# A change to a kernel

A Trainium2 kernel in raw Bass. Each change is traced through the code before it is run; then its result is given, and at the end why.

## The inputs

From the reference program:

~~~python
kernel_name = 'mk_vit_tower_d1_tok_img512_r4_0a3ec5'
~~~

The reference program's inputs, by name, type and shape:

~~~text
x: float32 [64, 3, 224, 224]
L0_tok_w: float32 [128, 768]
L0_tok_b: float32 [128]
L0_attn_Wq: float32 [512, 128]
L0_attn_Wkv: float32 [1024, 128]
L0_attn_Wo: float32 [128, 512]
L0_ffn_router_w: float32 [11, 128]
L0_ffn_W1: float32 [6, 128, 341]
L0_ffn_b1: float32 [6, 341]
L0_ffn_W2: float32 [6, 341, 128]
L0_ffn_b2: float32 [6, 128]
~~~

## The kernel

This version passes the check below. Parts that the changes do not touch are left out, as marked.

~~~python
import concourse.bass as bass
from concourse import mybir
from contextlib import ExitStack
P = 128
F32 = mybir.dt.float32
F32R = mybir.dt.float32r
U32 = mybir.dt.uint32
I32 = mybir.dt.int32
ALU = mybir.AluOpType
ACT = mybir.ActivationFunctionType
AX = mybir.AxisListType
IMAGES, CHANNELS, SIDE, PATCH = 64, 3, 224, 16
GRID = SIDE // PATCH
PLACES = GRID * GRID
D = 128
K_PATCH = CHANNELS * PATCH * PATCH
KT = K_PATCH // P
ROWS8 = P // PATCH
HEADS, DH = 8, 64
PAIRS = HEADS // 2
EXPERTS, FF, PARTS = 6, 341, 11
FT = -(-EXPERTS * FF // P)
FPAD = FT * P
FEW = EXPERTS // 2
FT_FEW = -(-FEW * FF // P)
EPS = 1e-5
MASKED = -1000000.0
TILES = PLACES * IMAGES // P
HALF_W = GRID // 2
CHUNKS = TILES // HALF_W
BODY = 2 * HALF_W
AHEAD = 3
PACK = AHEAD + 1
BEHIND = 2
START = BEHIND + 1
TURNS = (TILES - PACK - START) // BODY
HALVES = 2
IPAIRS = IMAGES // 2
PT = 2 * PLACES
HP = PLACES // 2
class Tile:
    def __init__(self, turn, k):
        self.turn, self.k = turn, k
    def plus(self, d):
        return Tile(self.turn, self.k + d)
    def count(self, per, extra):
        return self.turn * (per * BODY) + (per * self.k + extra)
    def looped(self):
        return not isinstance(self.turn, int)
    def real(self):
        return self.looped() or 0 <= self.k < TILES
def until(eng, sem, value):
    if not isinstance(value, int) or value > 0:
        eng.wait_ge(sem, value)
def steps(eng, step):
    for n in range(-PACK, START):
        step(Tile(0, n))
    with eng.Fori(0, TURNS) as turn:
        for n in range(START, START + BODY):
            step(Tile(turn, n))
    for n in range(START + TURNS * BODY, TILES + BEHIND):
        step(Tile(0, n))
class Pair:
    def __init__(self, turn, k):
        self.turn, self.k = turn, k
    def plus(self, d):
        return Pair(self.turn, self.k + d)
    def count(self, per, extra):
        return self.turn * (2 * per) + (per * self.k + extra)
    def number(self):
        return self.k if isinstance(self.turn, int) else None
    def first(self):
        return self.number() == 0
    def last(self):
        return self.number() == IPAIRS - 1
def pairs(eng, pair):
    for k in range(2):
        pair(Pair(0, k))
    with eng.Fori(0, (IPAIRS - 4) // 2) as turn:
        for k in range(2, 4):
            pair(Pair(turn, k))
    for k in range(IPAIRS - 2, IPAIRS):
        pair(Pair(0, k))
def build(nc, x, tok_w, tok_b, wq, wkv, wo, router_w, w1, b1, w2, b2, part_w, out):
    h1_dram = nc.dram_tensor("h1_dram", (IMAGES, PLACES, D), F32, kind="Internal").ap()
    ctx = ExitStack()
    with ctx:
        def sb(name, shape, dt=F32, at=ctx):
            return at.enter_context(nc.sbuf_tensor(name, shape, dt))
        def sem(name):
            return ctx.enter_context(nc.semaphore(name))
# ... lines 92 to 94 left out
        ident = sb("ident", [P, P])
# ... lines 96 to 101 left out
        eps = sb("eps", [P, 1])
        one = ExitStack()
# ... lines 104 to 118 left out
        h0 = sb("h0", [P, HALF_W, D], at=one)
        z = sb("z", [P, 2, D], at=one)
        zT = sb("zT", [P, HALF_W, P], at=one)
        zT_hi = sb("zT_hi", [P, 2, P], F32R, at=one)
        zT_lo = sb("zT_lo", [P, 2, P], F32R, at=one)
        kq = sb("kq", [P, HEADS, 2, P], at=one)
        vw = sb("vw", [P, 2, 2, PAIRS, D], at=one)
        sm = sb("sm", [P, 2, HEADS, IMAGES], at=one)
        pe_ = sb("pe_", [P, 2, HEADS, IMAGES], at=one)
        pT = sb("pT", [P, PAIRS, P], at=one)
        h1 = sb("h1", [P, 2, D], at=one)
        z2 = sb("z2", [P, 2, D], at=one)
        smax = sb("smax", [P, 2, HEADS], at=one)
        ssum = sb("ssum", [P, 2, HEADS], at=one)
        sinv = sb("sinv", [P, 2, HEADS], at=one)
        stats = sb("stats", [P, 2, 6], at=one)
        moments = sb("moments", [P, 2, 2], at=one)
        lnv = sb("lnv", [P, 2, 1], at=one)
        guess = sb("guess", [P, 2, 1], at=one)
        newt = sb("newt", [P, 2, 2], at=one)
        rstd = sb("rstd", [P, 2, 1], at=one)
        one.close()
        two = ExitStack()
        w1_hi = sb("w1_hi", [P, FPAD], F32R, at=two)
        w1_lo = sb("w1_lo", [P, FPAD], F32R, at=two)
        w2_hi = sb("w2_hi", [P, FT, D], F32R, at=two)
# ... lines 145 to 169 left out
        bank = [ctx.enter_context(nc.psum_tensor(f"bank{i}", [P, 512], F32)) for i in range(8)]
        xT_ps = bank[0:2]
        wide = bank[2:4]
        s_ps, t_ps, y_ps, h_ps = bank[4:8]
        tw_in, bias_in, attn_w_in, mlp_w_in = sem("tw_in"), sem("bias_in"), sem("attn_w_in"), sem("mlp_w_in")
        x_in = [sem("x_in0"), sem("x_in1")]
        consts, zeroed, prep_pe, prep_ev, prep_hi = \
            sem("consts"), sem("zeroed"), sem("prep_pe"), sem("prep_ev"), sem("prep_hi")
        packed = sem("packed")
        xT_ready, xT_done = sem("xT_ready"), sem("xT_done")
        proj_ready, h0_done = sem("proj_ready"), sem("h0_done")
        ln_vec = [sem("ln1_vec"), sem("ln2_vec")]
        ln_act = [sem("ln1_act"), sem("ln2_act")]
        z_ready, zT_ready, zT_done, zT_lo_done = \
            sem("z_ready"), sem("zT_ready"), sem("zT_done"), sem("zT_lo_done")
        kq_ready, kq_done = sem("kq_ready"), sem("kq_done")
        vw_ready, vw_done = sem("vw_ready"), sem("vw_done")
        s_ready, masked, max_done, shifted, exp_done, sum_done, inv_done, p_ready = \
            sem("s_ready"), sem("masked"), sem("max_done"), sem("shifted"), sem("exp_done"), \
            sem("sum_done"), sem("inv_done"), sem("p_ready")
        pT_ready, pT_done, pv_ready, h1_done = sem("pT_ready"), sem("pT_done"), sem("pv_ready"), sem("h1_done")
        h1_saved = [sem("h1_saved0"), sem("h1_saved1")]
        z2_ready, z2T_ready, z2T_done = sem("z2_ready"), sem("z2T_ready"), sem("z2T_done")
        route_vec, route_pe, route_act, route_pool = \
            sem("route_vec"), sem("route_pe"), sem("route_act"), sem("route_pool")
        w_hi_done, w_lo_done = sem("w_hi_done"), sem("w_lo_done")
        zp_hi_done, zp_ready = sem("zp_hi_done"), sem("zp_ready")
        up_ready, gelu_done, gw_hi_done, gw_ready, down_done = \
            sem("up_ready"), sem("gelu_done"), sem("gw_hi_done"), sem("gw_ready"), sem("down_done")
# ... lines 199 to 203 left out
        def load_x(eng, r, half):
            for a in range(2):
                src = x[:, :, bass.ds((2 * r + a) * PATCH, PATCH), half * HALF_W * PATCH:(half + 1) * HALF_W * PATCH]
                src = src.rearrange("b c y w -> b c y w")
                for c in range(CHANNELS):
                    eng.dma_start(xbuf[a * IMAGES:(a + 1) * IMAGES, half, c * PATCH:(c + 1) * PATCH, :],
                                  src[:, c, :, :]).then_inc(x_in[half], 16)
        X_DMAS = 2 * CHANNELS * 16
        def by_use(eng, mlp):
            used = eng.value_load(late_used[0:1, 0:1], min_val=0, max_val=1)
            with eng.If(used < 1):
                mlp(FT_FEW)
            with eng.Else():
                mlp(FT)
        @block.sync
        def _(sp):
            load_x(sp, 0, 0)
            load_x(sp, 0, 1)
            def save_h1(m):
                sp.wait_ge(h1_done, m.count(1, 1))
                r2 = m.k // GRID * 2
                w = m.k % GRID
                for a in range(2):
                    place = m.turn * (2 * GRID) + ((r2 + a) * GRID + w)
                    sp.dma_start(h1_dram[:, bass.ds(place, 1), :].rearrange("b o d -> b (o d)"),
                                 h1[a * IMAGES:(a + 1) * IMAGES, m.k % 2, :]).then_inc(h1_saved[m.k % 2], 16)
            def step(n):
                m = n.plus(AHEAD)
                if m.real() and m.k % HALF_W == HALF_W - 1 and (m.looped() or m.k + BODY < TILES):
                    sp.wait_ge(packed, m.count(1, 1))
                    load_x(sp, m.turn + (m.k // BODY + 1), m.k // HALF_W % 2)
                if n.plus(-1).real():
                    save_h1(n.plus(-1))
            steps(sp, step)
            for k in range(2):
                sp.wait_ge(h1_saved[k], 32 * TILES // 2)
            def load_h1(j):
                if j.number() not in (0, 1):
                    sp.wait_ge(o_done, j.count(1, -1))
                for b in range(2):
                    img = j.count(2, b)
                    sp.dma_start(h1_in[:, j.k % 2, 2 * b:2 * b + 2, :],
                                 h1_dram[bass.ds(img, 1), :, :].rearrange("o (p a) d -> (o p) a d", a=2)
                                 ).then_inc(h1_loaded[j.k % 2], 16)
            def save(j):
                sp.wait_ge(o_done, j.count(1, 1))
                for b in range(2):
                    img = j.count(2, b)
                    sp.dma_start(out[bass.ds(img, 1), :, :].rearrange("o (p a) d -> (o p) a d", a=2),
                                 o_sb[:, j.k % 2, 2 * b:2 * b + 2, :]).then_inc(o_saved[j.k % 2], 16)
            def pair(j):
                load_h1(j)
                if not j.first():
                    save(j.plus(-1))
                if j.last():
                    save(j)
# ... lines 260 to 263 left out
        def _(pool):
            pool.memset(ident[:, :], 0.0).then_inc(zeroed, 1)
            pool.memset(mask[:, :, :], 3.0e38).then_inc(zeroed, 1)
            pool.memset(eps[:, :], EPS).then_inc(consts, 1)
            pool.memset(b1_rows[:, :], 0.0).then_inc(zeroed, 1)
            pool.memset(w1_raw[:, EXPERTS * FF:FPAD], 0.0).then_inc(zeroed, 1)
# ... lines 270 to 279 left out
            def step(n):
                b = n.k % 2
                if n.real():
                    pool.wait_ge(max_done, n.count(1, 1))
                    pool.tensor_tensor(sm[:, b, :, :], sm[:, b, :, :],
                                       smax[:, b, :].unsqueeze(2).to_broadcast([P, HEADS, IMAGES]),
                                       ALU.subtract).then_inc(shifted, 1)
                if n.real():
                    pool.wait_ge(inv_done, n.count(1, 1))
                    pool.tensor_tensor(pe_[:, b, :, :], pe_[:, b, :, :],
                                       sinv[:, b, :].unsqueeze(2).to_broadcast([P, HEADS, IMAGES]),
                                       ALU.mult).then_inc(p_ready, 1)
            steps(pool, step)
            pool.wait_ge(z2T_done, TILES)
            for k in range(2):
                pool.wait_ge(h1_saved[k], 32 * TILES // 2)
            pool.memset(onehot[:, :], 1.0).then_inc(route_pool, 1)
            pool.iota(places[:, :], pattern=[[1, PARTS]], base=0, channel_multiplier=0,
# ... lines 298 to 308 left out
            def mlp(tiles):
                def weigh(j, t):
                    pool.wait_ge(gelu_done, j.count(tiles, t + 1))
                    if not (j.first() and t < 4):
                        pool.wait_ge(down_done, j.count(tiles, t - 3))
                    if t == 0:
                        pool.wait_ge(ewp_ready, j.count(1, 1))
                    pool.tensor_tensor(gw_hi[:, t % 4, :].rearrange("p (b s) -> p b s", b=2),
                                       g[:, t % 4, :].rearrange("p (b s) -> p b s", b=2),
                                       ewp[:, j.k % 2, t, :].unsqueeze(2).to_broadcast([P, 2, PLACES]),
                                       ALU.mult).then_inc(gw_hi_done, 1)
                def pair(j):
                    for t in range(tiles):
                        weigh(j, t)
# ... lines 323 to 326 left out
        def _(act):
            act.dma_start(tw_raw[:, :], tok_w).then_inc(tw_in, 16)
            act.dma_start(tok_bias[:, :], tok_b.partition_broadcast(P)).then_inc(bias_in, 16)
            for dst, src in ((wq_raw, wq), (wk_raw, wkv[0:HEADS * DH, :]), (wv_raw, wkv[HEADS * DH:2 * HEADS * DH, :])):
                act.dma_start(dst[:, :, :], src.rearrange("(t p) j -> p t j", p=P)).then_inc(attn_w_in, 16)
            act.dma_start(wo_raw[:, :], wo).then_inc(attn_w_in, 16)
            act.wait_ge(zeroed, 5)
# ... lines 334 to 347 left out
            for i in range(2):
                act.wait_ge(prep_pe, i + 1)
                act.activation(twT[:, 3 * i:3 * i + 3, :], bank[i][:, 0:3 * P].rearrange("p (k e) -> p k e", e=D),
                               ACT.Copy).then_inc(prep_ev, 1)
            for q in range(2):
                act.wait_ge(prep_pe, 4 + q)
                act.activation(qk_hi[:, q, :, :], bank[4 + q][:, :].rearrange("p (k e) -> p k e", e=D),
                               ACT.Copy, scale=DH ** -0.5).then_inc(prep_hi, 1)
            def log(m, which):
                act.wait_ge(ln_vec[which], m.count(5, 2))
                act.activation(lnv[:, which, :], moments[:, which, 1:2], ACT.Ln, bias=eps[:, 0:1]).then_inc(ln_act[which], 1)
            def exp(m, which):
                act.wait_ge(ln_act[which], m.count(2, 1))
                act.activation(guess[:, which, :], lnv[:, which, :], ACT.Exp, scale=-0.5).then_inc(ln_act[which], 1)
            def take_x(m, h):
                act.wait_ge(xT_ready, m.count(2, h + 1))
                until(act, proj_ready, m.count(1, 0))
                act.activation(xT[:, h, :, :], xT_ps[h][:, 0:3 * P].rearrange("p (k t) -> p k t", t=P),
                               ACT.Copy).then_inc(xT_done, 1)
            def take_vw(n, a):
                act.wait_ge(vw_ready, n.count(2, a + 1))
                if a == 0:
                    until(act, pv_ready, n.count(1, -1))
                act.activation(vw[:, n.k % 2, a, :, :], wide[a][:, :].rearrange("p (t f) -> p t f", f=D),
                               ACT.Copy).then_inc(vw_done, 1)
            def take_kq(m, i):
                act.wait_ge(kq_ready, m.count(2, i + 1))
                if i == 0:
                    until(act, s_ready, m.count(1, 0))
                act.activation(kq[:, 2 * i:2 * i + 2, :, :],
                               wide[i % 2][:, :].rearrange("p (h a t) -> p h a t", a=2, t=P),
                               ACT.Copy).then_inc(kq_done, 1)
            act.wait_ge(consts, 1)
            def step(n):
                emb, nrm, key, prev, last = n.plus(AHEAD), n.plus(2), n.plus(1), n.plus(-1), n.plus(-BEHIND)
                pair_due = n.k % 2 == 1 and key.real()
                if emb.real():
                    take_x(emb, 0)
                if last.real():
                    log(last, 1)
                if emb.real():
                    take_x(emb, 1)
                if last.real():
                    exp(last, 1)
                if n.real():
                    take_vw(n, 0)
                if nrm.real():
                    act.wait_ge(zT_ready, nrm.count(1, 1))
                    act.activation(zT_hi[:, nrm.k % 2, :], t_ps[:, 0:P], ACT.Copy)
                    act.activation(zT[:, nrm.k % HALF_W, :], t_ps[:, 0:P], ACT.Copy).then_inc(zT_done, 1)
                if n.real():
                    take_vw(n, 1)
                    act.wait_ge(shifted, n.count(1, 1))
                    until(act, pT_ready, n.count(1, -1))
                    act.activation(pe_[:, n.k % 2, :, :], sm[:, n.k % 2, :, :], ACT.Exp).then_inc(exp_done, 1)
                if prev.real():
                    act.wait_ge(pT_ready, prev.count(1, 1))
                    act.activation(pT[:, :, :], t_ps[:, :].rearrange("p (t q) -> p t q", q=P), ACT.Copy).then_inc(pT_done, 1)
                if pair_due:
                    take_kq(key, 0)
                if emb.real():
                    log(emb, 0)
                    exp(emb, 0)
                if pair_due:
                    for i in range(1, PAIRS):
                        take_kq(key, i)
                if last.real():
                    act.wait_ge(z2T_ready, last.count(1, 1))
                    w0 = last.turn * (2 * GRID) + (last.k // GRID * 2 * GRID + last.k % GRID)
                    for a in range(2):
                        act.activation(z2T[:, :, bass.ds(w0 + a * GRID, 1)].rearrange("p b o -> p (b o)"),
                                       h_ps[:, a * IMAGES:(a + 1) * IMAGES], ACT.Copy).then_inc(z2T_done, 1)
            steps(act, step)
            act.wait_ge(mlp_w_in, 8 * 16)
            act.wait_ge(p_ready, TILES)
            act.wait_ge(h1_saved[0], 32 * TILES // 2)
            act.wait_ge(h1_saved[1], 32 * TILES // 2)
            act.activation(w1_hi[:, :], w1_raw[:, :], ACT.Copy).then_inc(w_hi_done, 1)
            act.activation(w2_hi[:, :, :], w2_raw[:, :, :], ACT.Copy).then_inc(w_hi_done, 1)
            act.wait_ge(route_vec, 3)
            act.activation(gate[:, 1, 0:PARTS], gate[:, 0, 0:PARTS], ACT.Exp, bias=gate[:, 2, 8:9]).then_inc(route_act, 1)
            def mlp(tiles):
                def gelu(j, t):
                    act.wait_ge(up_ready, j.count(tiles, t + 1))
                    if not (j.first() and t < 4):
                        act.wait_ge(gw_ready, j.count(tiles, t - 3))
                    act.activation(g[:, t % 4, :], bank[t % 4][:, 0:PT], ACT.Gelu,
                                   bias=b1_col[:, t:t + 1]).then_inc(gelu_done, 1)
                def split_z(j):
                    until(act, up_ready, j.count(tiles, -tiles))
                    act.activation(zp_hi[:, j.k % 2, :],
                                   z2T[:, bass.ds(j.count(2, 0), 2), :].rearrange("p b t -> p (b t)"),
                                   ACT.Copy).then_inc(zp_hi_done, 1)
                def take_y(j):
                    act.wait_ge(down_done, j.count(tiles, tiles))
                    if not j.first():
                        act.wait_ge(o_ready, j.count(1, 0))
                    for b in range(2):
                        act.activation(yT[:, j.k % 2, b * PLACES:(b + 1) * PLACES],
                                       bank[4 + j.k % 2][:, b * PLACES:(b + 1) * PLACES], ACT.Identity,
                                       bias=b2p[:, j.k % 2, b:b + 1]).then_inc(yT_done, 1)
                def pair(j):
                    for t in range(tiles):
                        gelu(j, t)
                        if t == 1 and not j.last():
                            split_z(j.plus(1))
                        if t == 3 and not j.first():
                            take_y(j.plus(-1))
                    if j.last():
                        take_y(j)
                pairs(act, pair)
            act.activation(zp_hi[:, 0, :], z2T[:, 0:2, :].rearrange("p b t -> p (b t)"), ACT.Copy).then_inc(zp_hi_done, 1)
            act.wait_ge(route_vec, 19)
            act.wait_ge(late_known, 1)
            by_use(act, mlp)
        @block.tensor
        def _(pe):
            def mm3(o, a_hi, a_lo, b_hi, b_lo, start, stop):
                pe.matmul(o, a_hi, b_hi, start=start, stop=False)
                pe.matmul(o, a_lo, b_hi, start=False, stop=False)
                return pe.matmul(o, a_hi, b_lo, start=False, stop=stop)
# ... lines 469 to 490 left out
            pe.transpose(bank[3][:, 0:FT], b1_rows[:, :], ident[0:FT, 0:FT])
            pe.transpose(bank[3][:, 64:64 + PARTS], router_sb[:, :], ident[0:PARTS, 0:PARTS]).then_inc(prep_pe, 1)
            pe.wait_ge(prep_ev, 9)
            def turn_x(m, h):
                if h == 0:
                    pe.wait_ge(packed, m.count(1, 1))
                until(pe, xT_done, m.count(2, h - 1))
                for k in range(3):
                    row = (3 * h + k) * ROWS8
                    mm = pe.transpose(xT_ps[h][:, k * P:(k + 1) * P],
                                      patch[:, m.k % 2, row:row + ROWS8, :].rearrange("p r c -> p (r c)"), ident[:, :])
                mm.then_inc(xT_ready, 1)
            def project(m):
                pe.wait_ge(xT_done, m.count(2, 2))
                until(pe, z2T_done, m.count(2, -2 * 5))
                for k in range(KT):
                    h, kk = k // 3, k % 3
                    mm = pe.matmul(h_ps[:, 0:D], xT[:, h, kk, :], twT[:, k, :], start=(k == 0), stop=(k == KT - 1))
                mm.then_inc(proj_ready, 1)
            def turn_z(m):
                pe.wait_ge(z_ready, m.count(1, 1))
                until(pe, pT_done, m.count(1, -3))
                pe.transpose(t_ps[:, 0:P], z[:, m.k % 2, :], ident[:, :]).then_inc(zT_ready, 1)
            def keys(m, i):
                if i == 0:
                    pe.wait_ge(zT_lo_done, m.count(1, 2))
                if i < 2:
                    if m.looped() or m.k > 0:
                        pe.wait_ge(vw_done, m.count(2, i - 1))
                else:
                    pe.wait_ge(kq_done, m.count(2, i - 1))
                for q in range(2):
                    mm = mm3(wide[i % 2][:, q * 2 * P:(q + 1) * 2 * P], qk_hi[:, q, i, :], qk_lo[:, q, i, :],
                             zT_hi[:, :, :].rearrange("p a t -> p (a t)"), zT_lo[:, :, :].rearrange("p a t -> p (a t)"),
                             True, True)
                mm.then_inc(kq_ready, 1)
            def values(n, a):
                if n.k % 2 == 0:
                    pe.wait_ge(kq_done, n.count(2, a + 3))
                else:
                    pe.wait_ge(vw_done, n.count(2, a - 1))
                lhs = zT[:, n.k % HALF_W, a * IMAGES:(a + 1) * IMAGES]
                for q in range(2):
                    mm = pe.matmul(wide[a][q * IMAGES:(q + 1) * IMAGES, :], lhs, vo[:, q, :, :], start=True, stop=True)
                mm.then_inc(vw_ready, 1)
            def scores(n):
                pe.wait_ge(kq_done, n.count(2, 4 - n.k % 2 * 2))
                until(pe, masked, n.count(1, 0))
                for a in range(2):
                    t = slice(a * IMAGES, (a + 1) * IMAGES)
                    mm = pe.matmul(s_ps[t, :], zT[:, n.k % HALF_W, t], kq[:, :, n.k % 2, t], start=True, stop=True)
                mm.then_inc(s_ready, 1)
            def turn_p(m):
                pe.wait_ge(p_ready, m.count(1, 1))
                pe.wait_ge(zT_done, m.count(1, 4) if m.looped() else min(m.k + 4, TILES))
                for t in range(PAIRS):
                    mm = pe.transpose(t_ps[:, t * P:(t + 1) * P], pe_[:, m.k % 2, 2 * t:2 * t + 2, :].rearrange("p h k -> p (h k)"), ident[:, :])
                mm.then_inc(pT_ready, 1)
            def mix(m):
                pe.wait_ge(pT_done, m.count(1, 1))
                pe.wait_ge(vw_done, m.count(2, 2))
                until(pe, h1_done, m.count(1, 0))
                for t in range(PAIRS):
                    for a in range(2):
                        s = slice(a * IMAGES, (a + 1) * IMAGES)
                        mm = pe.matmul(y_ps[s, 0:D], pT[:, t, s], vw[:, m.k % 2, a, t, :],
                                       start=(t == 0), stop=(t == PAIRS - 1))
                mm.then_inc(pv_ready, 1)
            def turn_z2(m):
                pe.wait_ge(z2_ready, m.count(1, 1))
                h0_seen = m.count(1, 6) if m.looped() else min(m.k + 6, TILES)
                pe.wait_ge(h0_done, h0_seen)
                pe.transpose(h_ps[:, 0:P], z2[:, m.k % 2, :], ident[:, :]).then_inc(z2T_ready, 1)
            def step(n):
                emb, nrm, key, prev, last = n.plus(AHEAD), n.plus(2), n.plus(1), n.plus(-1), n.plus(-BEHIND)
                pair_due = n.k % 2 == 1 and key.real()
                if n.real():
                    scores(n)
                if emb.real():
                    turn_x(emb, 0)
                    turn_x(emb, 1)
                if n.real():
                    values(n, 0)
                if nrm.real():
                    turn_z(nrm)
                if n.real():
                    values(n, 1)
                if prev.real():
                    turn_p(prev)
                if emb.real():
                    project(emb)
                if pair_due:
                    keys(key, 0)
                    keys(key, 1)
                if prev.real():
                    mix(prev)
                if pair_due:
                    keys(key, 2)
                    keys(key, 3)
                if last.real():
                    turn_z2(last)
            steps(pe, step)
            pe.wait_ge(route_vec, 1)
            pe.wait_ge(z2T_done, 2 * TILES)
            pe.matmul(bank[6][0:IMAGES, 0:PARTS], zsum[:, :], routerT[:, :], start=True, stop=True).then_inc(route_pe, 1)
            pe.wait_ge(route_vec, 13)
            pe.transpose(bank[6][0:PARTS, 0:IMAGES], gate[:, 7, 0:PARTS], ident[0:IMAGES, 0:IMAGES]).then_inc(route_pe, 1)
            pe.wait_ge(route_vec, 14)
            pe.matmul(bank[6][0:EXPERTS, 0:IMAGES], part_sb[:, :], gateT[:, :], start=True, stop=True).then_inc(route_pe, 1)
# ... lines 600 to 609 left out
                def up(j, t):
                    if t == 0:
                        pe.wait_ge(zp_ready, j.count(1, 1))
                    if not (j.first() and t < 4):
                        pe.wait_ge(gelu_done, j.count(tiles, t - 3))
                    f = slice(t * P, (t + 1) * P)
                    mm3(bank[t % 4][:, 0:PT], w1_hi[:, f], w1_lo[:, f], zp_hi[:, j.k % 2, :], zp_lo[:, j.k % 2, :],
                        True, True).then_inc(up_ready, 1)
                def down(j, t):
                    pe.wait_ge(gw_ready, j.count(tiles, t + 1))
                    if t == 0 and j.number() not in (0, 1):
                        pe.wait_ge(yT_done, j.count(2, -2))
                    mm = mm3(bank[4 + j.k % 2][:, 0:PT], w2_hi[:, t, :], w2_lo[:, t, :], gw_hi[:, t % 4, :],
                             gw_lo[:, t % 4, :], t == 0, t == tiles - 1)
                    mm.then_inc(down_done, 1)
                    return mm
                def turn_y(j):
                    pe.wait_ge(yT_done, j.count(2, 2))
                    if not j.first():
                        pe.wait_ge(o_done, j.count(1, 0))
                    for b in range(2):
                        for a in range(2):
                            c = 2 * b + a
                            mm = pe.transpose(bank[6][0:HP, c * D:(c + 1) * D],
                                              yT[:, j.k % 2, b * PLACES + a:(b + 1) * PLACES:2], ident[:, :])
                    mm.then_inc(o_ready, 1)
# ... lines 636 to 638 left out
                def pair(j):
                    for t in range(tiles):
                        if t + lead < tiles:
                            up(j, t + lead)
                        elif not j.last():
                            up(j.plus(1), t + lead - tiles)
                        down(j, t)
                        if t == 5 and not j.first():
                            turn_y(j.plus(-1))
                    if j.last():
                        turn_y(j)
# ... lines 650 to 654 left out
        def _(dve):
            dve.wait_ge(prep_pe, 3)
            dve.tensor_copy(woT[:, :, :], bank[2][:, :].rearrange("p (t f) -> p t f", f=D)).then_inc(prep_ev, 1)
            for q in range(2):
                dve.wait_ge(prep_hi, 1 + q)
                dve.scalar_tensor_tensor(out=qk_lo[:, q, :, :], in0=bank[4 + q][:, :].rearrange("p (k e) -> p k e", e=D),
                                         scalar=DH ** -0.5, in1=qk_hi[:, q, :, :].bitcast(F32), op0=ALU.mult,
                                         op1=ALU.subtract).then_inc(prep_ev, 1)
            for q in range(2):
                dve.wait_ge(prep_pe, 6 + q)
                dve.tensor_copy(vo[:, q, :, :], bank[6 + q][:, :].rearrange("p (t f) -> p t f", f=D)).then_inc(prep_ev, 1)
            dve.wait_ge(prep_pe, 8)
            dve.tensor_copy(b1_col[:, :], bank[3][:, 0:FT]).then_inc(prep_ev, 1)
            dve.tensor_copy(routerT[:, :], bank[3][:, 64:64 + PARTS]).then_inc(prep_ev, 1)
            dve.wait_ge(bias_in, 16)
            dve.wait_ge(consts, 4)
            def stats_of(which, src):
                dve.bn_stats(stats[:, which, :], src).then_inc(ln_vec[which], 1)
            def moments_of(which):
                dve.bn_aggr(moments[:, which, :], stats[:, which, :]).then_inc(ln_vec[which], 1)
            def norm_apply(m, which, src, dst, done):
                y = guess[:, which, 0:1]
                dve.wait_ge(ln_act[which], m.count(2, 2))
                dve.tensor_scalar(newt[:, which, 0:1], moments[:, which, 1:2], EPS, y, ALU.add, ALU.mult).then_inc(ln_vec[which], 1)
                dve.wait_ge(ln_vec[which], m.count(5, 3))
                dve.tensor_scalar(newt[:, which, 1:2], newt[:, which, 0:1], y, -0.5, ALU.mult, ALU.mult).then_inc(ln_vec[which], 1)
                dve.wait_ge(ln_vec[which], m.count(5, 4))
                dve.tensor_scalar(rstd[:, which, :], newt[:, which, 1:2], 1.5, y, ALU.add, ALU.mult).then_inc(ln_vec[which], 1)
                dve.wait_ge(ln_vec[which], m.count(5, 5))
                dve.tensor_scalar(dst, src, moments[:, which, 0:1], rstd[:, which, 0:1], ALU.subtract, ALU.mult).then_inc(done, 1)
            def pack(m):
                c, w = m.k // HALF_W % 2, m.k % HALF_W
                if w == 0:
                    dve.wait_ge(x_in[c], m.turn * X_DMAS + X_DMAS * (m.k // BODY + 1))
                until(dve, xT_ready, m.count(2, -2))
                dve.tensor_copy(patch[:, m.k % 2, :, :], xbuf[:, c, :, w * PATCH:(w + 1) * PATCH]).then_inc(packed, 1)
            def step(n):
                emb, nrm, last = n.plus(AHEAD), n.plus(2), n.plus(-BEHIND)
                b = n.k % 2
                if last.real():
                    dve.wait_ge(pv_ready, last.count(1, 1))
                    k = last.k // 2
                    until(dve, h1_saved[last.k % 2], last.turn * (16 * BODY) + 32 * k)
                    dve.tensor_tensor(h1[:, last.k % 2, :], y_ps[:, 0:D], h0[:, last.k % HALF_W, :], ALU.add).then_inc(h1_done, 1)
                    dve.wait_ge(h1_done, last.count(1, 1))
                    stats_of(1, h1[:, last.k % 2, :])
                    until(dve, ln_vec[1], last.count(5, 1))
                if n.real():
                    dve.wait_ge(s_ready, n.count(1, 1))
                    until(dve, exp_done, n.count(1, -1))
                    dve.tensor_tensor(sm[:, b, :, :], s_ps[:, :].rearrange("p (h k) -> p h k", k=IMAGES),
                                      mask[:, :, :], ALU.min).then_inc(masked, 1)
                if last.real():
                    moments_of(1)
                if n.real():
                    dve.wait_ge(masked, n.count(1, 1))
                    dve.tensor_reduce(smax[:, b, :], sm[:, b, :, :], AX.X, ALU.max).then_inc(max_done, 1)
                if last.real():
                    norm_apply(last, 1, h1[:, last.k % 2, :], z2[:, last.k % 2, :], z2_ready)
                if nrm.real():
                    dve.wait_ge(zT_done, nrm.count(1, 1))
                    dve.tensor_tensor(zT_lo[:, nrm.k % 2, :], zT[:, nrm.k % HALF_W, :],
                                      zT_hi[:, nrm.k % 2, :].bitcast(F32), ALU.subtract).then_inc(zT_lo_done, 1)
                if n.real():
                    dve.wait_ge(exp_done, n.count(1, 1))
                    dve.tensor_reduce(ssum[:, b, :], pe_[:, b, :, :], AX.X, ALU.add).then_inc(sum_done, 1)
                if n.real():
                    dve.wait_ge(sum_done, n.count(1, 1))
                    dve.reciprocal(sinv[:, b, :], ssum[:, b, :]).then_inc(inv_done, 1)
                if emb.real():
                    dve.wait_ge(proj_ready, emb.count(1, 1))
                    dve.tensor_tensor(h0[:, emb.k % HALF_W, :], h_ps[:, 0:D], tok_bias[:, :], ALU.add).then_inc(h0_done, 1)
                    dve.wait_ge(h0_done, emb.count(1, 1))
                    stats_of(0, h0[:, emb.k % HALF_W, :])
                    dve.wait_ge(ln_vec[0], emb.count(5, 1))
                if n.plus(PACK).real():
                    pack(n.plus(PACK))
                if emb.real():
                    moments_of(0)
                    norm_apply(emb, 0, h0[:, emb.k % HALF_W, :], z[:, emb.k % 2, :], z_ready)
            steps(dve, step)
            rv = [0]
            def link(ins):
                rv[0] += 1
                ins.then_inc(route_vec, 1)
            dve.wait_ge(z2T_done, 2 * TILES)
            dve.wait_ge(p_ready, TILES)
            dve.wait_ge(h1_saved[0], 32 * TILES // 2)
            dve.wait_ge(h1_saved[1], 32 * TILES // 2)
            link(dve.tensor_reduce(zsum[:, :], z2T[:, :, :], AX.X, ALU.add))
            dve.wait_ge(w_hi_done, 1)
            dve.tensor_tensor(w1_lo[:, :], w1_raw[:, :], w1_hi[:, :].bitcast(F32), ALU.subtract).then_inc(w_lo_done, 1)
# ... lines 747 to 769 left out
            dve.tensor_scalar(gate[:, 6, 0:PARTS], places[:, :], gate[:, 2, 15:16], gate[:, 4, 1:2],
                              ALU.is_equal, ALU.mult).then_inc(w_lo_done, 1)
            dve.wait_ge(route_vec, 12)
            dve.wait_ge(w_lo_done, 3)
            dve.tensor_tensor(gate[:, 7, 0:PARTS], gate[:, 5, 0:PARTS], gate[:, 6, 0:PARTS], ALU.add).then_inc(w_lo_done, 1)
            dve.wait_ge(w_lo_done, 4)
            link(dve.tensor_scalar(gate[:, 7, 0:PARTS], gate[:, 7, 0:PARTS], gate[:, 2, 12:13], None, ALU.mult))
# ... lines 777 to 783 left out
            dve.wait_ge(route_pe, 4)
            dve.tensor_reduce(late_w[:, 0:1], bank[7][0:1, 0:IMAGES], AX.X, ALU.add).then_inc(late_vec, 1)
            dve.wait_ge(late_vec, 1)
            dve.tensor_scalar(late_used[:, :], late_w[:, 0:1], 0.0, None, ALU.is_gt).then_inc(late_known, 1)
# ... lines 788 to 793 left out
            def weights_of(j):
                img = j.count(2, 0)
                dve.tensor_copy(b2p[:, j.k % 2, :], b2w[:, bass.ds(img, 2)])
                dve.tensor_copy(ewp[:, j.k % 2, :, :], ew_unit[:, :, bass.ds(img, 2)]).then_inc(ewp_ready, 1)
            def split_z(j):
                b = j.k % 2
                src = z2T[:, bass.ds(j.count(2, 0), 2), :].rearrange("p b t -> p (b t)")
                dve.wait_ge(zp_hi_done, j.count(1, 1))
                dve.tensor_tensor(zp_lo[:, b, :], src, zp_hi[:, b, :].bitcast(F32), ALU.subtract).then_inc(zp_ready, 1)
            def add_h1(j):
                dve.wait_ge(o_ready, j.count(1, 1))
                k = j.k // 2
                dve.wait_ge(h1_loaded[j.k % 2], j.turn * 32 + 32 * (k + 1))
                until(dve, o_saved[j.k % 2], j.turn * 32 + 32 * k)
                dve.tensor_tensor(o_sb[:, j.k % 2, :, :], bank[6][0:HP, :].rearrange("p (c d) -> p c d", d=D),
                                  h1_in[:, j.k % 2, :, :], ALU.add).then_inc(o_done, 1)
            def mlp(tiles):
                def weigh(j, t):
# ... lines 812 to 823 left out
                def pair(j):
                    for t in range(tiles):
                        weigh(j, t)
                        if t == 2 and not j.last():
                            split_z(j.plus(1))
                        if t == 4 and not j.last():
                            weights_of(j.plus(1))
                        if t == 6 and not j.first():
                            add_h1(j.plus(-1))
                    if j.last():
                        add_h1(j)
# ... lines 835 to 838 left out
_INS = ['x', 'L0_tok_w', 'L0_tok_b', 'L0_attn_Wq', 'L0_attn_Wkv', 'L0_attn_Wo', 'L0_ffn_router_w', 'L0_ffn_W1',
        'L0_ffn_b1', 'L0_ffn_W2', 'L0_ffn_b2']
_PARTITIONS = [(6,), (5, 1), (4, 2), (4, 1, 1), (3, 3), (3, 2, 1), (3, 1, 1, 1), (2, 2, 2), (2, 2, 1, 1),
               (2, 1, 1, 1, 1), (1, 1, 1, 1, 1, 1)]
def kernel(**inputs):
# ... lines 844 to 849 left out
    for name in _INS:
        a = _np.ascontiguousarray(inputs[name])
        arrays[f"in_{name}"] = a
        args.append(nc.dram_tensor(f"in_{name}", a.shape, _mybir.dt.from_np(a.dtype), kind="ExternalInput").ap())
# ... lines 854 to 858 left out
    args.append(nc.dram_tensor("in_part_w", table.shape, F32, kind="ExternalInput").ap())
    out = nc.dram_tensor("out_0", (IMAGES, PLACES, D), F32, kind="ExternalOutput").ap()
# ... lines 861 to 864 left out
~~~

## The check

Each version is built for the chip and then run in the instruction-level simulator with its race detector on. The run must end, and the outputs must be finite and agree with the reference within bounds. A version can fail by a data race, a semaphore race, a deadlock, NaN or inf, wrong values, a read of memory that it has not written, or a refusal by the build. The simulator fills memory that was never written with NaN and refuses most reads of bytes that still belong to an earlier tile.

## Change 1, to the kernel above

~~~diff
--- before.py
+++ after.py
@@ -49,6 +49,9 @@
         return not isinstance(self.turn, int)
     def real(self):
         return self.looped() or 0 <= self.k < TILES
+def norms(n):
+    first, second = n.plus(AHEAD).real(), n.plus(-1).real()
+    return slice(0 if first else 1, 2 if second else 1)
 def until(eng, sem, value):
     if not isinstance(value, int) or value > 0:
         eng.wait_ge(sem, value)
@@ -135,7 +138,7 @@
         moments = sb("moments", [P, 2, 2], at=one)
         lnv = sb("lnv", [P, 2, 1], at=one)
         guess = sb("guess", [P, 2, 1], at=one)
-        newt = sb("newt", [P, 2, 2], at=one)
+        newt = sb("newt", [P, 2, 2, 1], at=one)
         rstd = sb("rstd", [P, 2, 1], at=one)
         one.close()
         two = ExitStack()
@@ -178,8 +181,9 @@
         packed = sem("packed")
         xT_ready, xT_done = sem("xT_ready"), sem("xT_done")
         proj_ready, h0_done = sem("proj_ready"), sem("h0_done")
-        ln_vec = [sem("ln1_vec"), sem("ln2_vec")]
-        ln_act = [sem("ln1_act"), sem("ln2_act")]
+        stats_done = [sem("stats1_done"), sem("stats2_done")]
+        moments_done, log_done, guess_done = sem("moments_done"), sem("log_done"), sem("guess_done")
+        newton = sem("newton")
         z_ready, zT_ready, zT_done, zT_lo_done = \
             sem("z_ready"), sem("zT_ready"), sem("zT_done"), sem("zT_lo_done")
         kq_ready, kq_done = sem("kq_ready"), sem("kq_done")
@@ -353,12 +357,12 @@
                 act.wait_ge(prep_pe, 4 + q)
                 act.activation(qk_hi[:, q, :, :], bank[4 + q][:, :].rearrange("p (k e) -> p k e", e=D),
                                ACT.Copy, scale=DH ** -0.5).then_inc(prep_hi, 1)
-            def log(m, which):
-                act.wait_ge(ln_vec[which], m.count(5, 2))
-                act.activation(lnv[:, which, :], moments[:, which, 1:2], ACT.Ln, bias=eps[:, 0:1]).then_inc(ln_act[which], 1)
-            def exp(m, which):
-                act.wait_ge(ln_act[which], m.count(2, 1))
-                act.activation(guess[:, which, :], lnv[:, which, :], ACT.Exp, scale=-0.5).then_inc(ln_act[which], 1)
+            def guess_rstd(n):
+                w = norms(n)
+                act.wait_ge(moments_done, n.count(1, AHEAD + 1))
+                act.activation(lnv[:, w, :], moments[:, w, 1:2], ACT.Ln, bias=eps[:, 0:1]).then_inc(log_done, 1)
+                act.wait_ge(log_done, n.count(1, AHEAD + 1))
+                act.activation(guess[:, w, :], lnv[:, w, :], ACT.Exp, scale=-0.5).then_inc(guess_done, 1)
             def take_x(m, h):
                 act.wait_ge(xT_ready, m.count(2, h + 1))
                 until(act, proj_ready, m.count(1, 0))
@@ -383,33 +387,23 @@
                 pair_due = n.k % 2 == 1 and key.real()
                 if emb.real():
                     take_x(emb, 0)
-                if last.real():
-                    log(last, 1)
-                if emb.real():
                     take_x(emb, 1)
-                if last.real():
-                    exp(last, 1)
                 if n.real():
                     take_vw(n, 0)
-                if nrm.real():
-                    act.wait_ge(zT_ready, nrm.count(1, 1))
-                    act.activation(zT_hi[:, nrm.k % 2, :], t_ps[:, 0:P], ACT.Copy)
-                    act.activation(zT[:, nrm.k % HALF_W, :], t_ps[:, 0:P], ACT.Copy).then_inc(zT_done, 1)
-                if n.real():
-                    take_vw(n, 1)
                     act.wait_ge(shifted, n.count(1, 1))
                     until(act, pT_ready, n.count(1, -1))
                     act.activation(pe_[:, n.k % 2, :, :], sm[:, n.k % 2, :, :], ACT.Exp).then_inc(exp_done, 1)
                 if prev.real():
                     act.wait_ge(pT_ready, prev.count(1, 1))
                     act.activation(pT[:, :, :], t_ps[:, :].rearrange("p (t q) -> p t q", q=P), ACT.Copy).then_inc(pT_done, 1)
+                if nrm.real():
+                    act.wait_ge(zT_ready, nrm.count(1, 1))
+                    act.activation(zT_hi[:, nrm.k % 2, :], h_ps[:, P:2 * P], ACT.Copy)
+                    act.activation(zT[:, nrm.k % HALF_W, :], h_ps[:, P:2 * P], ACT.Copy).then_inc(zT_done, 1)
+                if n.real():
+                    take_vw(n, 1)
                 if pair_due:
-                    take_kq(key, 0)
-                if emb.real():
-                    log(emb, 0)
-                    exp(emb, 0)
-                if pair_due:
-                    for i in range(1, PAIRS):
+                    for i in range(PAIRS):
                         take_kq(key, i)
                 if last.real():
                     act.wait_ge(z2T_ready, last.count(1, 1))
@@ -417,6 +411,8 @@
                     for a in range(2):
                         act.activation(z2T[:, :, bass.ds(w0 + a * GRID, 1)].rearrange("p b o -> p (b o)"),
                                        h_ps[:, a * IMAGES:(a + 1) * IMAGES], ACT.Copy).then_inc(z2T_done, 1)
+                if emb.real() or prev.real():
+                    guess_rstd(n)
             steps(act, step)
             act.wait_ge(mlp_w_in, 8 * 16)
             act.wait_ge(p_ready, TILES)
@@ -509,8 +505,8 @@
                 mm.then_inc(proj_ready, 1)
             def turn_z(m):
                 pe.wait_ge(z_ready, m.count(1, 1))
-                until(pe, pT_done, m.count(1, -3))
-                pe.transpose(t_ps[:, 0:P], z[:, m.k % 2, :], ident[:, :]).then_inc(zT_ready, 1)
+                until(pe, zT_done, m.count(1, 0))
+                pe.transpose(h_ps[:, P:2 * P], z[:, m.k % 2, :], ident[:, :]).then_inc(zT_ready, 1)
             def keys(m, i):
                 if i == 0:
                     pe.wait_ge(zT_lo_done, m.count(1, 2))
@@ -542,7 +538,7 @@
                 mm.then_inc(s_ready, 1)
             def turn_p(m):
                 pe.wait_ge(p_ready, m.count(1, 1))
-                pe.wait_ge(zT_done, m.count(1, 4) if m.looped() else min(m.k + 4, TILES))
+                until(pe, pT_done, m.count(1, 0))
                 for t in range(PAIRS):
                     mm = pe.transpose(t_ps[:, t * P:(t + 1) * P], pe_[:, m.k % 2, 2 * t:2 * t + 2, :].rearrange("p h k -> p (h k)"), ident[:, :])
                 mm.then_inc(pT_ready, 1)
@@ -571,12 +567,11 @@
                     turn_x(emb, 1)
                 if n.real():
                     values(n, 0)
-                if nrm.real():
-                    turn_z(nrm)
-                if n.real():
                     values(n, 1)
                 if prev.real():
                     turn_p(prev)
+                if nrm.real():
+                    turn_z(nrm)
                 if emb.real():
                     project(emb)
                 if pair_due:
@@ -668,19 +663,20 @@
             dve.tensor_copy(routerT[:, :], bank[3][:, 64:64 + PARTS]).then_inc(prep_ev, 1)
             dve.wait_ge(bias_in, 16)
             dve.wait_ge(consts, 4)
-            def stats_of(which, src):
-                dve.bn_stats(stats[:, which, :], src).then_inc(ln_vec[which], 1)
-            def moments_of(which):
-                dve.bn_aggr(moments[:, which, :], stats[:, which, :]).then_inc(ln_vec[which], 1)
-            def norm_apply(m, which, src, dst, done):
-                y = guess[:, which, 0:1]
-                dve.wait_ge(ln_act[which], m.count(2, 2))
-                dve.tensor_scalar(newt[:, which, 0:1], moments[:, which, 1:2], EPS, y, ALU.add, ALU.mult).then_inc(ln_vec[which], 1)
-                dve.wait_ge(ln_vec[which], m.count(5, 3))
-                dve.tensor_scalar(newt[:, which, 1:2], newt[:, which, 0:1], y, -0.5, ALU.mult, ALU.mult).then_inc(ln_vec[which], 1)
-                dve.wait_ge(ln_vec[which], m.count(5, 4))
-                dve.tensor_scalar(rstd[:, which, :], newt[:, which, 1:2], 1.5, y, ALU.add, ALU.mult).then_inc(ln_vec[which], 1)
-                dve.wait_ge(ln_vec[which], m.count(5, 5))
+            def newton_step(n):
+                w = norms(n)
+                y = guess[:, w, :]
+                dve.wait_ge(guess_done, n.count(1, AHEAD + 1))
+                dve.scalar_tensor_tensor(out=newt[:, w, 0, :], in0=moments[:, w, 1:2], scalar=EPS, in1=y,
+                                         op0=ALU.add, op1=ALU.mult).then_inc(newton, 1)
+                dve.wait_ge(newton, n.count(3, 3 * AHEAD + 1))
+                dve.scalar_tensor_tensor(out=newt[:, w, 1, :], in0=newt[:, w, 0, :], scalar=-0.5, in1=y,
+                                         op0=ALU.mult, op1=ALU.mult).then_inc(newton, 1)
+                dve.wait_ge(newton, n.count(3, 3 * AHEAD + 2))
+                dve.scalar_tensor_tensor(out=rstd[:, w, :], in0=newt[:, w, 1, :], scalar=1.5, in1=y,
+                                         op0=ALU.add, op1=ALU.mult).then_inc(newton, 1)
+                dve.wait_ge(newton, n.count(3, 3 * AHEAD + 3))
+            def norm_apply(which, src, dst, done):
                 dve.tensor_scalar(dst, src, moments[:, which, 0:1], rstd[:, which, 0:1], ALU.subtract, ALU.mult).then_inc(done, 1)
             def pack(m):
                 c, w = m.k // HALF_W % 2, m.k % HALF_W
@@ -689,49 +685,52 @@
                 until(dve, xT_ready, m.count(2, -2))
                 dve.tensor_copy(patch[:, m.k % 2, :, :], xbuf[:, c, :, w * PATCH:(w + 1) * PATCH]).then_inc(packed, 1)
             def step(n):
-                emb, nrm, last = n.plus(AHEAD), n.plus(2), n.plus(-BEHIND)
+                emb, nrm, prev, last = n.plus(AHEAD), n.plus(AHEAD - 1), n.plus(-1), n.plus(-BEHIND)
                 b = n.k % 2
-                if last.real():
-                    dve.wait_ge(pv_ready, last.count(1, 1))
-                    k = last.k // 2
-                    until(dve, h1_saved[last.k % 2], last.turn * (16 * BODY) + 32 * k)
-                    dve.tensor_tensor(h1[:, last.k % 2, :], y_ps[:, 0:D], h0[:, last.k % HALF_W, :], ALU.add).then_inc(h1_done, 1)
-                    dve.wait_ge(h1_done, last.count(1, 1))
-                    stats_of(1, h1[:, last.k % 2, :])
-                    until(dve, ln_vec[1], last.count(5, 1))
                 if n.real():
                     dve.wait_ge(s_ready, n.count(1, 1))
                     until(dve, exp_done, n.count(1, -1))
                     dve.tensor_tensor(sm[:, b, :, :], s_ps[:, :].rearrange("p (h k) -> p h k", k=IMAGES),
                                       mask[:, :, :], ALU.min).then_inc(masked, 1)
-                if last.real():
-                    moments_of(1)
-                if n.real():
                     dve.wait_ge(masked, n.count(1, 1))
                     dve.tensor_reduce(smax[:, b, :], sm[:, b, :, :], AX.X, ALU.max).then_inc(max_done, 1)
+                if nrm.real() or last.real():
+                    newton_step(n.plus(-1))
+                if nrm.real():
+                    norm_apply(0, h0[:, nrm.k % HALF_W, :], z[:, nrm.k % 2, :], z_ready)
                 if last.real():
-                    norm_apply(last, 1, h1[:, last.k % 2, :], z2[:, last.k % 2, :], z2_ready)
+                    norm_apply(1, h1[:, last.k % 2, :], z2[:, last.k % 2, :], z2_ready)
+                if n.real():
+                    dve.wait_ge(exp_done, n.count(1, 1))
+                    dve.tensor_reduce(ssum[:, b, :], pe_[:, b, :, :], AX.X, ALU.add).then_inc(sum_done, 1)
+                    dve.wait_ge(sum_done, n.count(1, 1))
+                    dve.reciprocal(sinv[:, b, :], ssum[:, b, :]).then_inc(inv_done, 1)
                 if nrm.real():
                     dve.wait_ge(zT_done, nrm.count(1, 1))
                     dve.tensor_tensor(zT_lo[:, nrm.k % 2, :], zT[:, nrm.k % HALF_W, :],
                                       zT_hi[:, nrm.k % 2, :].bitcast(F32), ALU.subtract).then_inc(zT_lo_done, 1)
-                if n.real():
-                    dve.wait_ge(exp_done, n.count(1, 1))
-                    dve.tensor_reduce(ssum[:, b, :], pe_[:, b, :, :], AX.X, ALU.add).then_inc(sum_done, 1)
-                if n.real():
-                    dve.wait_ge(sum_done, n.count(1, 1))
-                    dve.reciprocal(sinv[:, b, :], ssum[:, b, :]).then_inc(inv_done, 1)
                 if emb.real():
                     dve.wait_ge(proj_ready, emb.count(1, 1))
                     dve.tensor_tensor(h0[:, emb.k % HALF_W, :], h_ps[:, 0:D], tok_bias[:, :], ALU.add).then_inc(h0_done, 1)
                     dve.wait_ge(h0_done, emb.count(1, 1))
-                    stats_of(0, h0[:, emb.k % HALF_W, :])
-                    dve.wait_ge(ln_vec[0], emb.count(5, 1))
+                    dve.bn_stats(stats[:, 0, :], h0[:, emb.k % HALF_W, :]).then_inc(stats_done[0], 1)
+                if prev.real():
+                    dve.wait_ge(pv_ready, prev.count(1, 1))
+                    until(dve, h1_saved[prev.k % 2], prev.turn * (16 * BODY) + 32 * (prev.k // 2))
+                    dve.tensor_tensor(h1[:, prev.k % 2, :], y_ps[:, 0:D], h0[:, prev.k % HALF_W, :], ALU.add).then_inc(h1_done, 1)
+                    dve.wait_ge(h1_done, prev.count(1, 1))
+                    dve.bn_stats(stats[:, 1, :], h1[:, prev.k % 2, :]).then_inc(stats_done[1], 1)
+                if emb.real():
+                    dve.wait_ge(stats_done[0], emb.count(1, 1))
+                if prev.real():
+                    dve.wait_ge(stats_done[1], prev.count(1, 1))
                 if n.plus(PACK).real():
                     pack(n.plus(PACK))
-                if emb.real():
-                    moments_of(0)
-                    norm_apply(emb, 0, h0[:, emb.k % HALF_W, :], z[:, emb.k % 2, :], z_ready)
+                for which, tile in ((0, emb), (1, prev)):
+                    if tile.real():
+                        mom = dve.bn_aggr(moments[:, which, :], stats[:, which, :])
+                if emb.real() or prev.real():
+                    mom.then_inc(moments_done, 1)
             steps(dve, step)
             rv = [0]
             def link(ins):
~~~

### Trace

1. The diff, in order.
- `norms(n)` is new: it returns a slice over the two norm slots.
- `newt` becomes [P,2,2,1], with the same bytes.
- `ln_vec` and `ln_act` (4 semaphores) become `stats_done` (2), `moments_done`, `log_done`, `guess_done` and `newton`.
- ACT: `log` and `exp` become `guess_rstd(n)` at the step's end. The zT copies move after the pT copy and read `h_ps[:, P:2 * P]` (bank 7) instead of `t_ps` (bank 5). `take_kq` becomes one loop.
- PE: `turn_z` writes `h_ps[:, P:2 * P]`, waits on `zT_done`, and comes after `turn_p`. `turn_p` waits on `pT_done`.
- DVE: a batched `newton_step`, z normalised one step later, h1 computed one step earlier (`prev`), and `bn_aggr` at the end.

2. Constants. TILES = 196*64/128 = 98, BODY = 14, and TURNS = (98-4-3)//14 = 6. Steps run n = -4..2, then 3..86 looped, then 87..99. The largest looped emb is 89, so the `looped()` shortcut in `real` is safe.

3. Do the batched norm counts line up? `moments_done` rises once in each step with emb or prev real, n = -3..98, and that is 102 increments. At n = -3 `guess_rstd` waits for n+4 = 1, and at n = 98 for 102. `log_done` and `guess_done` match. On DVE at step n, `newton_step(n.plus(-1))` waits `guess_done` >= n+3: 1 at n = -2, and 102 at n = 99. `newton` gains 3 per call: at n = -2 the argument is -3, so the waits are 1, 2, 3. In the loop, 14 per turn and 42 per turn match `count`. The counts hold.

4. Slices and operands. `norms` gives 0:1 for n = -3..0, 0:2 from n = 1 to 94, and 1:2 for n = 95..98. At n = 1 `moments[:,1]` is first written at that step's end, before that step's `guess_rstd`. `newt[:, w, 0, :]`, `moments[:, w, 1:2]` and `guess[:, w, :]` all have shape [P,k,1]. They are SBUF operands starting at partition 0, so no quadrant mismatch arises. No unwritten slot is read.

5. Does one increment on the last `bn_aggr` cover both? The two are on the same FIFO engine, and the Trainium skill calls the ScalarE and VectorE queues strict FIFO. The two write different slots. The same shape exists at `zT_hi` followed by `zT ... then_inc(zT_done, 1)`, but that is only an analogue. The explicit waits `stats_done[0]` and `stats_done[1]` guard the inputs of both. A fault here would need out-of-order completion on one FIFO engine, which nothing suggests.

6. Removed waits: is pT safe? ACT writes pT for n-1 at step n, while mix(n-2) read the old one. For real n, `take_vw(n, 0)` waits `pv_ready` >= n-1. At n = 98 that is absent, but `guess_rstd(97)` waited `moments_done`, which follows DVE's `pv_ready` wait for tile 96. That closes it.

7. Is t_ps safe in `turn_p`? Only turn_p writes bank 5 in the steps now, and `until(pe, pT_done, m.count(1, 0))` waits for the previous copy. The bank is clean.

8. Can the new order deadlock? At step n DVE produces z_ready(n+2) from the guess of step n-1 before it waits `exp_done(n)`. PE passes `turn_p(n-1)` on p_ready from step n-1, then turn_z. ACT does exp(n), pT(n-1), then zT(n+2). DVE's zT_lo and `proj_ready` waits follow, and project(n+3) needs only earlier work. keys at odd n needs `zT_lo_done` n+3, produced in this DVE step. mix then feeds h1, the moments and the guess. turn_z2 needs `h0_done` n+4, which DVE raises before waiting for mix. No cycle appears.

9. Other slots. zT_hi at step n+1 overwrites what keys read at step n, but ACT waited on every `kq_ready` in `take_kq`. zT_lo follows `zT_done`. z is rewritten after the `zT_done` wait of an earlier step. z2 is rewritten after `guess_done`, and ACT's z2T wait precedes it. h1 is guarded by `h1_saved`, with 32*(k//2) plus 224 per turn. These all close.

10. Bank 7 now has three writers on PE: turn_z (cols 128:256), project (0:128), turn_z2 (0:128). Its readers are ACT zT copies, DVE h0, and ACT z2T copies. The Trainium skill says a PE write and an ACT or DVE access to one bank and quadrant collide even at disjoint columns, so each pair needs an order.
- turn_z(n+2) against h0(n+2): z_ready follows it on DVE. Closed.
- turn_z(n+2) against z2T(n-3): guess of step n-1 follows the z2T reads on ACT and precedes z_ready. Closed.
- turn_z2(n-2) against zT(n+2): `h0_done` n+4 follows DVE's `zT_done` wait. Closed.
- h0(n+3) against the zT(n+2) read: the same DVE wait. Closed.

11. project(n+3) against the ACT reads of zT(n+2): is there an order? PE issues `turn_z(nrm)` and directly afterwards `project(emb)`. The waits in project are `pe.wait_ge(xT_done, m.count(2, 2))` and `until(pe, z2T_done, m.count(2, -2 * 5))`. At n = -2, nrm = 0 and emb = 1: turn_z(0) raises `zT_ready` to 1. ACT then reads `h_ps[:, P:2 * P]` twice. project(1) waits `xT_done` >= 4, met by `take_x(1, 1)` earlier in that ACT step, and the z2T threshold is -8, so no wait is made. Six matmuls write bank 7, all 128 partitions, while ACT reads it. At n = 20, project(23) waits `xT_done` 48 and `z2T_done` 36, both from before the zT copy of tile 22. Nothing names `zT_done` 23.

12. Could an indirect order exist? ACT's `zT_done` reaches PE only through the next `turn_z`, through `zT_lo_done` in keys, or through h0_done in turn_z2, all after project. In the other direction, ACT waits only `zT_ready`. So the pair is unordered in every step having both tiles. The old code turned z into t_ps, so this pair lay in separate banks.

13. Values. The columns differ, and the `start` flag of project clears bits but not data, so the zT bytes survive in a byte-level model. PE order keeps the six-matmul group whole. Wrong numbers would come only from the collision itself.

14. Weighing. Counts, slots and progress hold. The one open pair is PE `project` writing bank 7 against ACT's zT_hi and zT reads of the same bank, from n = -2 on. The remaining doubt is whether the detector works by bank or by bytes; by bytes the version would pass. The forecast is a data race as a PSUM bank conflict.

Verdict before the run: it fails with a data race (chance of passing: 30 in 100).

### Result

The version failed with a data race.

~~~text
PsumBankConflict: PSUM bank conflict (core 0): PE WRITE(bank7) and the earlier Activation READ(bank7) both use PSUM bank 7, partitions 0-31, and nothing orders them: the earlier instruction is Activation instruction #26 and engine PE is only synchronized with Activation instructions through #24.
Prior Instruction I-1335 : ACT Activation out=[dt.float32@zT_set:[[896, 128], [1, 128]]] in=[dt.float32@bank7_set+128:[[512, 128], [1, 128]], 0, 1, 0] func=ActivationFunctionType.Copy  update:S[zT_done]++1
Current Instruction I-3177 :  PE Matmult wait:S[xT_done]>=4 out=[dt.float32@bank7_set:[[512, 128], [1, 128]]] in=[dt.float32@twT_set:[[768, 128], [1, 128]], dt.float32@xT_set:[[768, 128], [1, 128]]] start_tensor_calc=True stop_tensor_calc=False tile_size=(128, 128) tile_position=(0, 0) 
~~~

## Trying a fix

Step 11 of the trace found this fault. The message's PE matmul, waiting `xT_done` >= 4, is project(1) writing bank 7; the ACT read at `bank7_set+128` that raises `zT_done` is the second copy of tile 0. A repair must make `project` wait for tile m-1's copies.

~~~diff
--- before.py
+++ after.py
@@ -499,4 +499,5 @@
             def project(m):
                 pe.wait_ge(xT_done, m.count(2, 2))
+                until(pe, zT_done, m.count(1, 0))
                 until(pe, z2T_done, m.count(2, -2 * 5))
                 for k in range(KT):
~~~

`project(m)` now starts after m zT copies, so both reads of tile m-1 precede its first matmul; tile 0 needs no wait. ACT reaches the copies after exp(n) and pT(n-1), neither of which needs project(n+3), so no cycle appears. The next `zT_done` increment follows a later `turn_z`, so the count is safe. At n = 95 `keys` waits for tile 97's `zT_lo_done`, which covers `turn_z2`. A hidden fault in the batched norms or the hand-over remains possible. Chance of passing: 86 in 100.

The patched version passed the check.

The run confirms that the added `until(pe, zT_done, m.count(1, 0))` closes the printed pair and that no deadlock follows; the patched version was not run on a chip. The patch cures the fault: PE now starts `project(m)` only after both copies of tile m-1. It gives up the overlap of those copies with `project` and keeps the whole change. The same wait in `turn_z` is now redundant, since `project(m)` has already made it one step earlier. The word "must" in the try is too strong: a bank that `project` does not write would also keep this pair apart.

## Why change 1 failed

The deciding rule is the Trainium skill's, in its PSUM page: accesses by two engines are kept apart by bank and 32-partition quadrant, disjoint columns included. Before the change z was turned into `t_ps`, bank 5, so `project` met no zT reader in bank 7. The page reports `PSUM_COLLISION` and wrong reads on trn2 when such accesses overlap, so a run on the chip can go wrong as well.

The trace in hindsight. Step 11 decided it, and the run bore out its finding.

A false statement, step 12: `zT_done` reaches PE "only through the next `turn_z`, through `zT_lo_done` in keys, or through h0_done in turn_z2". At odd n from 1 on, `keys(key, 1)` also waits `vw_done` >= 2(n+1)+0 = 2n+2, raised by `take_vw(n, 1)`, which ACT issues after the zT copies. That wait too comes after `project`, so the finding stands.

Step 10 gives a reason that fails at n = 95. There `turn_z2(93)` waits `h0_done` >= min(99, 98) = 98, which DVE raised at step 94, before its `zT_done` wait for tile 97. The pair is still closed, because `keys(96, 0)` waits `zT_lo_done` >= 98 earlier in the same PE step.

The doubt in steps 13 and 14, bank or bytes, is settled: the columns were disjoint and the checker still objected. The patched version keeps the batched norms, so the closures of steps 3 and 4 agree with its pass.

To carry over. When a change moves a PE result into a PSUM bank that other matmuls already write, check that each PE write to that bank is ordered against the new reader, directly or through a chain of waits, wherever the two share a 32-partition quadrant, even at disjoint columns. For a write that comes after the read, a wait that only an earlier instruction of the reading engine satisfies does not cover it.
